# A change to a kernel

A Trainium2 kernel in raw Bass. Each change is traced through the code before it is run; then its result is given, and at the end why.

## The inputs

From the reference program:

~~~python
kernel_name = 'mk_perceiver_d1_seqx_r4_843d24'
~~~

The reference program's inputs, by name, type and shape:

~~~text
x: float32 [32, 64, 256]
ctx_768: float32 [32, 1601, 192]
L0_xattn_Wq: float32 [256, 1024]
L0_xattn_Wkv: float32 [192, 2048]
L0_xattn_Wproj: float32 [1024, 256]
L0_xattn_bproj: float32 [256]
L0_attn_W_in: float32 [1024, 256]
L0_attn_conv_w: float32 [512, 4]
L0_attn_conv_b: float32 [512]
L0_attn_W_xproj: float32 [33, 512]
L0_attn_A_log: float32 [16]
L0_attn_D_param: float32 [512]
L0_attn_W_out: float32 [256, 512]
L0_ffn_gW1: float32 [256, 256]
L0_ffn_gb1: float32 [256]
L0_ffn_gW2: float32 [8, 256]
L0_ffn_gb2: float32 [8]
L0_ffn_eW1: float32 [8, 1024, 256]
L0_ffn_eb1: float32 [8, 1024]
L0_ffn_eW2: float32 [8, 256, 1024]
L0_ffn_eb2: float32 [8, 256]
~~~

## The kernel

This version passes the check below. Parts that the changes do not touch are left out, as marked.

~~~python
from contextlib import ExitStack
import numpy as np
import concourse.bass as bass
from concourse import mybir
F32 = mybir.dt.float32
F16 = mybir.dt.float16
ALU = mybir.AluOpType
ACT = mybir.ActivationFunctionType
AX_X = mybir.AxisListType.X
P = 128
B, T, C = 32, 64, 256
J, CTX = 1601, 192
H, DK = 16, 64
HP = H // 2
PAIR_TOK = 2 * T
NPAIR = B // 2
JT = J // P
JR = J - JT * P
JN = JT + 1
C1 = CTX - P
SCALE = DK ** -0.5
EPS = 1e-5
DI, DS, DC = 512, 16, 4
# ... lines 24 to 28 left out
def bank(psum, i, n=512):
    return psum[:, 512 * i:512 * i + n]
class LayerNorm:
    def __init__(self, nc, ctx, tag, X, ident, psum, xT, nhalf, xn=None):
        def sb(name, shape):
            return ctx.enter_context(nc.sbuf_tensor(f"{tag}_{name}", shape, F32))
        def sem(name):
            return ctx.enter_context(nc.semaphore(f"{tag}_{name}"))
        self.X, self.ident, self.psum, self.xT, self.nhalf = X, ident, psum, xT, nhalf
        self.stats = sb("stats", [P, NPAIR, 6])
        self.diff = sb("diff", [P, NPAIR])
        self.var = sb("var", [P, NPAIR])
        self.mean = sb("mean", [P, NPAIR])
        self.rstd = sb("rstd", [P, NPAIR])
        self.xn = xn if xn is not None else sb("xn", [P, NPAIR, C])
        self.stats_done = sem("stats_done")
        self.var_done = sem("var_done")
        self.rstd_done = sem("rstd_done")
        self.wrapped = sem("wrapped")
        self.normed = sem("normed")
        self.turned = sem("turned")
        self.kept = sem("kept")
    def statistics(self, dve):
        st = self.stats
        with dve.Fori(0, NPAIR // 8) as i:
            for u in range(8):
                n = i * 8 + u
                dve.bn_stats(st[:, bass.ds(n, 1), :].rearrange("p a s -> p (a s)"),
                             self.X[:, bass.ds(n, 1), :].rearrange("p a c -> p (a c)")).then_inc(self.stats_done, 1)
        dve.wait_ge(self.stats_done, NPAIR)
        dve.tensor_tensor(self.diff[:, :], st[:, :, 1], st[:, :, 4], ALU.subtract).then_inc(self.stats_done, 1)
        dve.tensor_tensor(self.mean[:, :], st[:, :, 1], st[:, :, 4], ALU.add).then_inc(self.stats_done, 1)
        dve.tensor_tensor(self.var[:, :], st[:, :, 2], st[:, :, 5], ALU.add).then_inc(self.stats_done, 1)
        dve.wait_ge(self.stats_done, NPAIR + 1)
        dve.scalar_tensor_tensor(self.rstd[:, :], self.diff[:, :], 0.25, self.diff[:, :], ALU.mult,
                                 ALU.mult).then_inc(self.stats_done, 1)
        dve.wait_ge(self.stats_done, NPAIR + 4)
        dve.tensor_scalar(self.mean[:, :], self.mean[:, :], 0.5, None, ALU.mult).then_inc(self.stats_done, 1)
        dve.scalar_tensor_tensor(self.diff[:, :], self.var[:, :], 1.0 / C, self.rstd[:, :], ALU.mult,
                                 ALU.add).then_inc(self.stats_done, 1)
        dve.wait_ge(self.stats_done, NPAIR + 6)
        dve.tensor_scalar(self.var[:, :], self.diff[:, :], EPS, None, ALU.add).then_inc(self.var_done, 1)
    def vector(self, dve):
        self.statistics(dve)
        dve.wait_ge(self.rstd_done, 1)
        for n in range(NPAIR):
            dve.tensor_scalar(self.xn[:, n, :], self.X[:, n, :], self.mean[:, n:n + 1], self.rstd[:, n:n + 1],
                              ALU.subtract, ALU.mult).then_inc(self.normed, 1)
    def gpsimd(self, pool):
        pool.wait_ge(self.var_done, 1)
        pool.tensor_tensor(self.rstd[:, :], self.var[:, :], self.nhalf[:, :], ALU.pow).then_inc(self.rstd_done, 1)
    def turn(self, pe, g):
        pe.wait_ge(self.normed, 2 * g + 2)
        if g >= 4:
            pe.wait_ge(self.kept, g - 3)
# ... lines 84 to 87 left out
        ins.then_inc(self.turned, 1)
    def keep(self, act, g):
        act.wait_ge(self.turned, g + 1)
        act.activation(self.xT[:, :, 2 * g * P:(2 * g + 2) * P].rearrange("p k (n t) -> p k n t", n=2),
                       bank(self.psum, 4 + g % 4).rearrange("p (n k t) -> p k n t", n=2, k=2),
                       ACT.Copy).then_inc(self.kept, 1)
# ... lines 94 to 101 left out
        half = Q0[:, :, :, :].rearrange("p s b n -> p (s b n)")
# ... lines 103 to 128 left out
def build(nc, a, out):
    with ExitStack() as top:
        def sem(name):
            return top.enter_context(nc.semaphore(name))
        def tensor_in(ctx):
            def sb(name, shape, dt=F32):
                return ctx.enter_context(nc.sbuf_tensor(name, shape, dt))
            return sb
        sb = tensor_in(top)
        psum = top.enter_context(nc.psum_tensor("psum", [P, 8 * 512], F32))
        X = sb("X", [P, NPAIR, C])
        ident = sb("ident", [P, P])
        nhalf = sb("nhalf", [P, NPAIR])
        xT = sb("xT", [P, 2, B * T + 2 * PAIR_TOK])
        XS = nc.dram_tensor("x_rows", (B * T, C), F32, kind="Internal").ap()
        with ExitStack() as mid:
            Q0 = tensor_in(mid)("Q0", [P, 4, 2, H * T], F16)
            ss = StateSpaceWeights(Q0, sem)
            attention(nc, a, sem, tensor_in, psum, X, ident, nhalf, xT, Q0, ss)
            state_space(nc, a, sem, tensor_in, psum, X, ident, nhalf, xT, XS, ss)
        experts(nc, a, out, sem, tensor_in, psum, X, ident, nhalf, xT)
# ... lines 150 to 156 stand in the diff
        qT = sb("qT", [P, HP, 2, PAIR_TOK], F16)
        Q = [Q0, sb("Q1", [P, 4, 2, H * T], F16)]
        yN = [sb(f"yN{i}", [P, JN, 2 * CTX], F16) for i in range(2)]
        yT = [sb(f"yT{i}", [P, 3, J + 1], F16) for i in range(2)]
# ... lines 161 to 169 stand in the diff
        Oh = [sb(f"Oh{i}", [P, 3 * P], F16) for i in range(2)]
        OT = sb("OT", [P, HP, 2, 3, P], F16)
        R = [sb(f"R{i}", [P, 2, 4, PAIR_TOK], F16) for i in range(2)]
        mx = sb("mx", [P, 4])
        nb = sb("nb", [P, 2])
        den = sb("den", [P, 4])
        rden = sb("rden", [P, 4])
        bpr = sb("bpr", [P, C])
# ... lines 178 to 193 stand in the diff
        psM = bank(psum, 7)
        wk_flat = WkD[:, :, :, :, :].rearrange("p w g h n -> p w (g h n)")
        CUTS = HP // 2
        def fold_bank(n):
            return bank(psum, 4 + n % 3).rearrange("p (g c) -> p g c", c=C)
# ... lines 199 to 204 left out
        piece_cut = sem("piece_cut")
        pad_set = sem("halves_padded")
        scored = sem("scored")
        maxed = sem("maxed")
        biased = sem("biased")
        expd = sem("expd")
# ... lines 211 to 218 stand in the diff
        o_hi = sem("o_hi")
        o_kept = sem("o_kept")
        o_turned = [sem(f"o_turned{i}") for i in range(2)]
        valued = sem("valued")
# ... lines 223 to 232 left out
        NT = 16 * NPAIR
        BEHIND = 2
        def place(G):
            p, t = divmod(G, 16)
            b, tt = divmod(t, HP)
# ... lines 238 to 246 left out
        def _(sp):
            def load(K):
                be, part = divmod(K, PIECES)
                s, done = stage[K % RING], loaded[K % RING]
                yt, yn = a["ctxT"][be], a["ctxN"][be]
                if K >= RING:
                    sp.wait_ge(piece_cut, K - RING + 1)
                if part < 2:
                    cols = half_cols(part)
                    sp.dma_start(s[:, 0:cols.stop - cols.start], yt[0:P, cols]).then_inc(done, 16)
                elif part < 4:
                    cols = half_cols(part)
                    sp.dma_start(s[0:C1, 0:cols.stop - cols.start], yt[P:CTX, cols]).then_inc(done, 16)
                    sp.dma_start(s[C1:P, 0:cols.stop - cols.start], yt[P:CTX, cols]).then_inc(done, 16)
                elif part < 7:
                    m = 4 * (part - 4)
# ... lines 263 to 275 stand in the diff
            sp.dma_start(Wpr, a["Wproj"].rearrange("(g p) n -> p g n", p=P)).then_inc(wpr_in, 16)
# ... lines 277 to 285 stand in the diff
                if p:
                    sp.wait_ge(valued, 2 * (p - 1) + tt // 4 + 1)
                sp.dma_start_transpose(OT[:, tt, b, :, :], Oh[G % 2][:, :]).then_inc(o_turned[G % 2], 16)
            for G in range(NT + BEHIND + 1):
                if G < NT:
# ... lines 291 to 302 stand in the diff
                    if G == B * PIECES - PIECES - 2:
                        sp.wait_ge(scored, 2 * 16 * (NPAIR - 1))
                    n = G - (B * PIECES - PIECES - 2)
# ... lines 306 to 308 left out
        def _(pool):
            def cut(K):
                be, part = divmod(K, PIECES)
                s, N_, T_ = stage[K % RING], yN[be % 2], yT[be % 2]
                if be == 1 and part == 4:
                    pool.wait_ge(wvp_done, CUTS)
                if be >= 2 and part == 0:
                    pool.wait_ge(scored, 2 * HP * (be - 1))
                if be >= 2 and part == 4:
                    pool.wait_ge(summed, HP * (be - 1))
                pool.wait_ge(loaded[K % RING], loaded_by(K))
                if part < 4:
                    cols = half_cols(part)
                    v = s[:, 0:cols.stop - cols.start]
                    if part < 2:
                        pool.tensor_copy(T_[:, 0, cols], v).then_inc(hi_cut, 1)
                        pool.wait_ge(hi_cut, K + 1)
                        pool.tensor_tensor(T_[:, 2, cols], v, T_[:, 0, cols], ALU.subtract).then_inc(piece_cut, 1)
# ... lines 327 to 333 stand in the diff
                    pool.tensor_copy(N_[0:r, m:m + w, 0:CTX], v).then_inc(hi_cut, 1)
# ... lines 335 to 342 stand in the diff
            for G in range(NT):
                p, t = divmod(G, 16)
                if t == 8:
                    if p == 0:
# ... lines 347 to 374 stand in the diff
                    for h2 in range(2):
                        for w in range(2):
                            ins = pe.matmul(ps[:, (2 * c + h2) * P:(2 * c + h2 + 1) * P],
                                            WkD[:, w, g, h2, c * P:(c + 1) * P], qT[:, g, h2, :],
                                            start=(w == 0), stop=(w == 1))
                ins.then_inc(qk_done, 1)
            def score(G):
                p, t, b, tt = place(G)
                if tt == 0:
                    pe.wait_ge(piece_cut, PIECES * (G // HP) + 4)
                if t == 0:
# ... lines 386 to 396 stand in the diff
                b = G // HP % 2
                if G % HP == 0:
                    pe.wait_ge(piece_cut, PIECES * (G // HP + 1))
                if G:
# ... lines 401 to 408 stand in the diff
                    ins = pe.matmul(psO[:, 0:CTX], lT[G % 2][0:k, n, :], yN[b][0:k, n, 0:CTX], start=False, stop=(n == JN - 1))
                ins.then_inc(summed, 1)
            def values(n):
                p, half = divmod(n, 2)
                for i in range(2):
                    pe.wait_ge(o_turned[i], 8 * (16 * p + HP + 4 * half + 4))
                for j in range(4):
                    g = 4 * half + j
                    for i, (s, w, part) in enumerate([(0, 0, 0), (2, 0, 0), (0, 1, 0), (1, 0, 1), (1, 1, 1)]):
                        for h2 in range(2):
                            cols = slice(h2 * DK, h2 * DK + DK)
                            ins = pe.matmul(psM[cols, j * P:(j + 1) * P].rearrange("p (b t) -> p b t", b=2),
# ... lines 421 to 432 left out
            def turn_rows(g):
                pe.wait_ge(ln.normed, 2 * g + 2)
# ... lines 435 to 437 left out
                ins.then_inc(ln.turned, 1)
            def turn_next(g):
                pe.wait_ge(ln2.normed, 2 * g + 2)
                if g == 0:
                    pe.wait_ge(expd, NT)
                if g >= 4:
                    pe.wait_ge(ln2.kept, g - 3)
# ... lines 445 to 449 left out
                ins.then_inc(ln2.turned, 1)
            def fold(n):
# ... lines 452 to 457 left out
                for j in range(2):
# ... lines 459 to 461 left out
                    else:
                        for s in range(2):
                            pe.matmul(ps[:, j, 0:P], WvS[:, g, s, :], ident[:, :], start=(s == 0), stop=(s == 1))
                        for h2 in range(2):
                            cols = slice(h2 * DK, h2 * DK + DK)
                            for rows in (slice(0, C1), slice(C1, P)):
                                ins = pe.matmul(ps[rows, j, P + h2 * DK:P + h2 * DK + DK], WvS[:, g, 2, cols], ident[:, cols],
                                                start=True, stop=True)
# ... lines 470 to 478 stand in the diff
                if g in (0, 3):
                    pe.wait_ge(q_kept, g // 3 + 1)
                if g >= 4:
                    pe.wait_ge(qk_lo, g - 3)
                qk_group(g, bank(psum, (2 + g) % 4))
            for G in range(NT + BEHIND + 5):
                p, t = divmod(G, 16)
                if G < NT:
                    score(G)
                if BEHIND <= G < NT + BEHIND:
                    gather(G - BEHIND)
                for g in {NT + 1: range(4), NT + 3: range(4, 7), NT + 6: range(7, 8)}.get(G, ()):
# ... lines 491 to 496 left out
                if t == 4 and p:
                    if p + 1 < NPAIR:
                        pe.wait_ge(qk_lo, HP * (p + 1) + 2)
# ... lines 500 to 504 left out
                if t == 12 and p % 2 == 0 and p + 2 < NPAIR:
                    pe.wait_ge(qk_lo, HP * (p + 2))
                    turn_rows(p // 2 + 1)
                if t == 15 and G < NT:
# ... lines 509 to 515 stand in the diff
                if t in STEPS and p + 1 < NPAIR:
# ... lines 517 to 523 stand in the diff
                        pe.wait_ge(q_kept, 2 * p + 2 + i)
                    else:
                        pe.wait_ge(qk_lo, HP * (p + 1) + i - 2)
                        if t == 5 and p:
# ... lines 528 to 533 left out
        def _(act):
            def q_copy(n, ps=psM):
                half = n % 2
                act.wait_ge(q_done, n + 1)
                for h2 in range(2):
                    rows = slice(DK * h2, DK * h2 + DK)
                    ins = act.activation(qT[rows, 4 * half:4 * half + 4, h2, :], ps[rows, :].rearrange("p (g t) -> p g t", g=4),
                                         ACT.Copy)
                ins.then_inc(q_hi, 1)
            def qk_high(n, ps=psM):
                p, g = divmod(n, HP)
                act.wait_ge(qk_done, n + 1)
                for c in range(2):
                    ins = act.activation(Q[p % 2][:, c, :, 2 * g * T:(2 * g + 2) * T].rearrange("p b (h t) -> p h b t", h=2),
                                         ps[:, 2 * c * P:(2 * c + 2) * P].rearrange("p (h b t) -> p h b t", h=2, b=2),
                                         ACT.Copy)
# ... lines 550 to 558 stand in the diff
                act.wait_ge(recip, G + 1)
                act.activation(Olo[:, :], psO[:, CTX:2 * CTX], ACT.Copy, scale=rden[:, G % 4:G % 4 + 1]).then_inc(olo_kept, 1)
            def o_high(G):
                act.wait_ge(normed, G + 1)
                if G >= 2:
                    act.wait_ge(o_turned[G % 2], 16 * (G // 2))
                act.activation(Oh[G % 2][:, 0:CTX], psT[:, 0:CTX], ACT.Copy).then_inc(o_hi, 1)
            def r_high(n):
                act.wait_ge(valued, n + 1)
                if n >= 2:
                    act.wait_ge(projected, n - 1)
                act.activation(R[n % 2][:, 0, :, :], psM.rearrange("p (g t) -> p g t", g=4), ACT.Copy).then_inc(r_hi, 1)
            def keep_next(g):
# ... lines 572 to 589 stand in the diff
                qk_high(g, bank(psum, (2 + g) % 4))
            for G in range(NT + BEHIND + 5):
                p, t = divmod(G, 16)
                if G < NT:
                    exponentials(G)
                if BEHIND + 1 <= G < NT + BEHIND + 1:
                    o_high(G - BEHIND - 1)
                for g in {NT + 2: range(4), NT + 3: range(4, 7), NT + 6: range(7, 8)}.get(G, ()):
                    keep_next(g)
                if BEHIND <= G < NT + BEHIND:
                    sum_low(G - BEHIND)
                if G < 2:
                    for n in range(CUTS * G, CUTS * G + CUTS):
# ... lines 603 to 608 stand in the diff
                    r_high(2 * p)
                if t in STEPS and p + 1 < NPAIR:
                    i = STEPS.index(t)
                    if i < 2:
                        q_copy(2 * p + 2 + i)
                    else:
                        qk_high(HP * (p + 1) + i - 2)
        @block.vector
        def _(dve):
            def q_low(n, ps=psM):
                half = n % 2
                dve.wait_ge(q_hi, n + 1)
                for h2 in range(2):
                    rows, other = slice(DK * h2, DK * h2 + DK), slice(DK - DK * h2, P - DK * h2)
                    ins = dve.tensor_tensor(qT[other, 4 * half:4 * half + 4, h2, :], ps[rows, :].rearrange("p (g t) -> p g t", g=4),
                                            qT[rows, 4 * half:4 * half + 4, h2, :], ALU.subtract)
                ins.then_inc(q_kept, 1)
            def qk_low(n, ps=psM):
                p, g = divmod(n, HP)
                dve.wait_ge(qk_hi, n + 1)
                for c in range(2):
                    hi, lo = (Q[p % 2][:, s, :, 2 * g * T:(2 * g + 2) * T].rearrange("p b (h t) -> p h b t", h=2)
                              for s in (c, 2 + c))
                    ins = dve.tensor_tensor(lo, ps[:, 2 * c * P:(2 * c + 2) * P].rearrange("p (h b t) -> p h b t", h=2, b=2),
                                            hi, ALU.subtract)
# ... lines 634 to 640 stand in the diff
                dve.tensor_scalar(nb[:, G % 2:G % 2 + 1], mx[:, m:m + 1], mx[:, m + 1:m + 2], -SCALE,
# ... lines 642 to 650 stand in the diff
            def normalise(G):
                dve.wait_ge(olo_kept, G + 1)
                if G:
                    dve.wait_ge(o_kept, G)
                dve.scalar_tensor_tensor(psT[:, 0:CTX], psO[:, 0:CTX], rden[:, G % 4:G % 4 + 1], Olo[:, :], ALU.mult,
                                         ALU.add).then_inc(normed, 1)
            def o_low(G):
                o = Oh[G % 2]
                dve.wait_ge(o_hi, G + 1)
                dve.tensor_tensor(o[:, CTX:2 * P], psT[:, P:CTX], o[:, P:CTX], ALU.subtract)
                dve.tensor_tensor(o[:, 2 * P:], psT[:, 0:P], o[:, 0:P], ALU.subtract).then_inc(o_kept, 1)
            def r_low(n):
                dve.wait_ge(r_hi, n + 1)
                dve.tensor_tensor(R[n % 2][:, 1, :, :], psM.rearrange("p (g t) -> p g t", g=4), R[n % 2][:, 0, :, :],
                                  ALU.subtract).then_inc(r_kept, 1)
# ... lines 666 to 694 stand in the diff
                w = slice(512 * g, 512 * g + 512)
                dve.wait_ge(wk_hi, g // 4 + 1)
                dve.tensor_tensor(wk_flat[:, 1, w], Wk32[:, w], wk_flat[:, 0, w], ALU.subtract).then_inc(wk_lo, 1)
            def fold_low(n):
# ... lines 699 to 711 stand in the diff
            for g in range(HP):
                qk_low(g, bank(psum, (2 + g) % 4))
            for G in range(NT + BEHIND + 5):
# ... lines 715 to 720 stand in the diff
                    o_low(G - BEHIND - 1)
                if G == NT + 1:
                    dve.wait_ge(ln2.rstd_done, 1)
                    dve.wait_ge(lo_kept, NT)
                    dve.wait_ge(scored, 2 * NT)
                    dve.wait_ge(summed, NT - 1)
                    next_rows(range(8))
                if G == NT + 3:
                    next_rows(range(8, NPAIR - 1))
                if BEHIND <= G < NT + BEHIND:
                    normalise(G - BEHIND)
                if G < 2:
                    for n in range(CUTS * G, CUTS * G + CUTS):
# ... lines 734 to 743 stand in the diff
                        q_low(2 * p + 2 + i)
                    else:
                        qk_low(HP * (p + 1) + i - 2)
                if t == 6 and p:
                    dve.wait_ge(projected, 2 * p)
                    dve.wait_ge(x_biased, p)
# ... lines 750 to 760 stand in the diff
    x_by_step = sem("x_by_step")
    x_stored = sem("x_stored")
    Dp, eA, ss_in = ss.Dp, ss.eA, ss.loaded
    GB = P // DS
    NG = B // GB
# ... lines 766 to 769 left out
    with ExitStack() as ctx:
        sb = tensor_in(ctx)
        xD = sb("xD", [P, KD, B * T])
# ... lines 773 to 783 left out
        with ExitStack() as cs:
# ... lines 785 to 809 left out
            PARTS = (slice(0, NG - 1), slice(NG - 1, NG))
            pad_set = sem("pad_set")
            block = cs.enter_context(nc.Block())
            @block.sync
            def _(sp):
                sp.dma_start(XS.rearrange("(n p) c -> p n c", p=P), X[:, :, :]).then_inc(x_stored, 16)
                by_batch = a["sel"].rearrange("(h t b) s m -> h b t s m", h=2, b=GB)
                for h in range(2):
                    for b in range(GB):
                        lo = 64 * h + 8 * b
                        sp.dma_start(sel[lo:lo + 8, :, :], by_batch[h, b]).then_inc(sel_in, 16)
                sp.wait_ge(x_stored, 16)
                rows = XS.rearrange("(b q j) c -> j b q c", q=T // 4, j=4)
                for j in range(4):
                    sp.dma_start(X[32 * j:32 * j + 32, :, :], rows[j]).then_inc(x_by_step, 16)
            def low(engine, g, tiles):
# ... lines 826 to 832 left out
            def _(pe):
# ... lines 834 to 866 left out
                def spread_dbl(part):
                    gs = PARTS[part]
                    for q in range(3):
                        for b in range(GB):
                            lo = (GB - 1 - b) * DS
# ... lines 872 to 898 left out
            def _(act):
                act.wait_ge(ss_in, 128)
                act.wait_ge(pad_set, 1)
# ... lines 902 to 913 left out
                def dt_exponential(part):
                    cols = slice(PARTS[part].start * T, PARTS[part].stop * T)
                    act.wait_ge(dt_step, 16 * part + 1)
                    act.activation(w[1][:, cols], w[0][:, cols], ACT.Exp).then_inc(dt_exp, 1)
                def decays(part):
                    gs = PARTS[part]
                    act.wait_ge(dt_step, 16 * part + 16)
                    act.activation(dec[:, gs, :].rearrange("p g t -> p (g t)"), w[4][:, gs.start * T:gs.stop * T], ACT.Exp,
                                   scale=-1.0).then_inc(dt_exp, 1)
# ... lines 923 to 968 left out
            def _(dve):
# ... lines 970 to 975 left out
                def small_low(g):
                    dve.wait_ge(xd_hi, g + 1)
                    hi, lo = (xd[:, h, g, :, :].rearrange("p b t -> p (b t)") for h in range(2))
# ... lines 979 to 1049 left out
        h2 = [sb(f"h2_{g}", [P, DI]) for g in range(NG)]
# ... lines 1051 to 1080 left out
        def _(dve):
# ... lines 1082 to 1093 left out
            def add(p):
# ... lines 1095 to 1117 left out
        def _(act):
# ... lines 1119 to 1123 left out
            for t in range(T):
                for g in range(NG):
                    act.wait_ge(clipped, NG * t + g + 1)
                    act.activation(h1[g][:, :], hs[g][(t + 1) % 2][:, :], ACT.Copy,
                                   scale=dec[:, g, t:t + 1]).then_inc(h1_done, 1)
# ... lines 1129 to 1205 left out
def experts(nc, a, out, sem, tensor_in, psum, X, ident, nhalf, xT):
    NQ = T // 4
    with ExitStack() as ctx:
        sb = tensor_in(ctx)
# ... lines 1210 to 1216 left out
        hT = sb("hT", [P, B * T])
# ... lines 1218 to 1257 left out
        def cut(pool, st, j):
# ... lines 1259 to 1262 left out
            hi, lo = (v[st % 2][:, 4 * j:4 * j + 4, :].rearrange("p (k u) n -> p k (u n)", k=2) for v in (whi, wlo))
# ... lines 1264 to 1280 left out
        with ExitStack() as cs:
# ... lines 1282 to 1288 left out
            xn = W1[0][:, :, :].rearrange("p t n -> p (t n)")[:, 0:NPAIR * C].rearrange("p (n c) -> p n c", c=C)
# ... lines 1290 to 1294 left out
            ln = LayerNorm(nc, cs, "ln3", X, ident, psum, xT, nhalf, xn)
# ... lines 1296 to 1409 left out
        def mixed_out(st, u):
            s, cols = st % 4, slice(16 * u, 16 * u + 16)
# ... lines 1412 to 1435 left out
        def _(pe):
# ... lines 1437 to 1477 left out
            def apply2(ob, q):
                Q, r = divmod(q, 2)
# ... lines 1480 to 1549 left out
        def _(dve):
# ... lines 1551 to 1553 left out
            def add(ob, Q):
# ... lines 1555 to 1559 left out
            def gate_rows(q):
                rows = slice(32 * q, 32 * q + 32)
# ... lines 1562 to 1574 left out
def kernel(**inputs):
# ... lines 1576 to 1581 left out
    WkS = np.zeros((2, DK, HP, 2, 2 * P), np.float32)
    WvS = np.zeros((2, DK, HP, 3, P), np.float32)
    for h2 in range(2):
# ... lines 1585 to 1623 left out
~~~

## The check

Each version is built for the chip and then run in the instruction-level simulator with its race detector on. The run must end, and the outputs must be finite and agree with the reference within bounds. A version can fail by a data race, a semaphore race, a deadlock, NaN or inf, wrong values, a read of memory that it has not written, or a refusal by the build. The simulator fills memory that was never written with NaN and refuses most reads of bytes that still belong to an earlier tile. The race detector takes semaphore waits and drains, with what follows from them, as order. Queue order serves between TensorE's matmuls and transposes, except in the row-tile case below; on another engine it does not order a compute instruction's write after an earlier compute instruction's read, whatever the distance. It also counts as data races, when nothing orders them, two engines on one PSUM bank and 32-partition quadrant, reads included; two matmuls from different row tiles of one tiling mode into one bank and quadrant; and two Pool instructions in which different Q7 cores both read or both write the same 16 partitions, the cores being counted from each operand's start partition. A wait on an engine's compute instruction covers its earlier compute instructions. Most reads of SBUF or PSUM bytes last written under another tensor's name are refused, padding included.

## Change 1, to the kernel above

~~~diff
--- before.py
+++ after.py
@@ -150,7 +150,8 @@
 def attention(nc, a, sem, tensor_in, psum, X, ident, nhalf, xT, Q0, ss):
     with ExitStack() as ctx:
         sb = tensor_in(ctx)
-        Wq = sb("Wq", [P, 2, H * DK])
+        Wq16 = sb("Wq16", [P, 2, 2, H * DK], F16)
+        xh = sb("xh", [P, 2, 2, 2 * PAIR_TOK], F16)
         WkD = sb("WkD", [P, 2, HP, 2, 2 * P], F16)
         Wv16 = sb("Wv16", [P, 2, HP, 2, P], F16)
         Wp16 = sb("Wp16", [P, 2, HP, C], F16)
@@ -161,9 +162,11 @@
         JH = 801
         PIECES, RING = 8, 3
         stage = [sb(f"stage{i}", [P, JH]) for i in range(RING)]
-        prob = sb("prob", [P, J])
-        ph = sb("ph", [P, JN * P], F16)
-        pl = sb("pl", [P, JN * P], F16)
+        xT_flat = xT[:, :, :].rearrange("p k t -> p (k t)")
+        halves = xT_flat[:, B * T + 2 * PAIR_TOK:].bitcast(F16)
+        prob = [xT_flat[:, 0:J], sb("prob", [P, J])[:, :]]
+        ph = [halves[:, 0:JN * P], sb("ph", [P, JN * P], F16)[:, :]]
+        pl = [halves[:, JN * P:2 * JN * P], sb("pl", [P, JN * P], F16)[:, :]]
         hT = [sb(f"hT{i}", [P, JN, P], F16) for i in range(2)]
         lT = [sb(f"lT{i}", [P, JN, P], F16) for i in range(2)]
         Olo = sb("Olo", [P, CTX])
@@ -178,16 +181,22 @@
         Wk32 = Q[1][:, :, :, :].rearrange("p s b n -> p (s b n)").bitcast(F32)
         WvS = Wk32[:, 0:HP * 3 * P].rearrange("p (g s n) -> p g s n", g=HP, s=3)
         Wpr = yN[1][:, :, :].rearrange("p n c -> p (n c)")[:, 0:2 * HP * C].bitcast(F32).rearrange("p (g c) -> p g c", g=HP)
+        Wq32 = OT[:, :, :, :, :].rearrange("p g b s n -> p (g b s n)").bitcast(F32)[:, 0:2 * H * DK].rearrange("p (k n) -> p k n", k=2)
         xn = xT[:, :, B * T:]
         ln = LayerNorm(nc, ctx, "ln1", X, ident, psum, xT, nhalf, xn)
+        shift = sb("shift", [P, NPAIR])
+        shifted = sem("shifted")
         ln2 = LayerNorm(nc, ctx, "ln2", X, ident, psum, xT, nhalf, xn)
         XN2 = [v.bitcast(F32)[:, 0:9 * C].rearrange("p (n c) -> p n c", c=C)
                for v in (yN[0][:, :, :].rearrange("p n c -> p (n c)"), yT[0][:, :, :].rearrange("p s j -> p (s j)"))]
-        x_in, w_in, wk_in, bias_in = sem("x_in"), sem("w_in"), sem("wk_in"), sem("bias_in")
+        x_in, x_rest, w_in, wk_in, bias_in = sem("x_in"), sem("x_rest"), sem("w_in"), [sem("wk_in0"), sem("wk_in1")], sem("bias_in")
+        wq_hi, wq_lo, rows_hi, rows_kept = sem("wq_hi"), sem("wq_lo"), sem("rows_hi"), sem("rows_kept")
         half_set, wk_hi, wk_lo, x_biased = sem("half_set"), sem("wk_hi"), sem("wk_lo"), sem("x_biased")
         wpr_in, wvs_in = sem("wpr_in"), sem("wvs_in")
         wvp_done, wvp_hi, wvp_kept = sem("wvp_done"), sem("wvp_hi"), sem("wvp_kept")
-        psS = psum[:, 0:2048]
+        SB = 223
+        psS = psum[:, SB:SB + J]
+        CHUNKS = [(max(0, 512 * c - SB), min(J, 512 * (c + 1) - SB)) for c in range(4)]
         psP = bank(psum, 4, C)
         psT = bank(psum, 5)
         psO = bank(psum, 6)
@@ -211,8 +220,8 @@
         recip = sem("recip")
         hi_kept = sem("hi_kept")
         lo_kept = sem("lo_kept")
-        hi_turned = sem("hi_turned")
-        lo_turned = sem("lo_turned")
+        hi_turned = [sem(f"hi_turned{i}") for i in range(2)]
+        lo_turned = [sem(f"lo_turned{i}") for i in range(2)]
         summed = sem("summed")
         olo_kept = sem("olo_kept")
         normed = sem("normed")
@@ -263,13 +272,15 @@
                     sp.dma_start(s[:, 0:4 * CTX].rearrange("p (m c) -> p m c", c=CTX), yn[:, m:m + 4, :]).then_inc(done, 16)
                 else:
                     sp.dma_start(s[0:JR, 0:CTX], a["ctxR"][be]).then_inc(done, 16)
-            sp.dma_start(X[:, :, :], a["x"].rearrange("(n p) c -> p n c", p=P)).then_inc(x_in, 16)
+            rows = a["x"].rearrange("(n p) c -> p n c", p=P)
+            sp.dma_start(X[:, 0:2, :], rows[:, 0:2, :]).then_inc(x_in, 16)
+            sp.dma_start(Wq32, a["Wq"].rearrange("(k p) n -> p k n", p=P)).then_inc(w_in, 16)
             sp.dma_start(ident[:, :], a["ident"]).then_inc(x_in, 16)
             Wk4 = Wk32.rearrange("p (g h n) -> p g h n", g=HP, h=2)
-            for h2 in range(2):
-                for rows in (slice(0, DK), slice(DK, P)):
-                    sp.dma_start(Wk4[rows, :, h2, :], a["WkS"][h2 * DK:(h2 + 1) * DK, :, h2, :]).then_inc(wk_in, 16)
-            sp.dma_start(Wq[:, :, :], a["Wq"].rearrange("(k p) n -> p k n", p=P)).then_inc(w_in, 16)
+            for g in (0, 4):
+                for h2 in range(2):
+                    for half in (slice(0, DK), slice(DK, P)):
+                        sp.dma_start(Wk4[half, g:g + 4, h2, :], a["WkS"][h2 * DK:(h2 + 1) * DK, g:g + 4, h2, :]).then_inc(wk_in[g // 4], 16)
             for K in range(RING):
                 load(K)
             sp.dma_start(bpr[:, :], a["bproj"].partition_broadcast(P)).then_inc(bias_in, 16)
@@ -277,9 +288,10 @@
             load(RING)
             sp.wait_ge(wk_lo, HP)
             sp.dma_start(WvS, a["WvS"]).then_inc(wvs_in, 16)
+            sp.dma_start(X[:, 2:, :], rows[:, 2:, :]).then_inc(x_rest, 16)
             for K in range(RING + 1, PIECES + 2):
                 load(K)
-            sp.wait_ge(pad_set, 2)
+            sp.wait_ge(pad_set, 4)
             def turn_o(G):
                 p, t, b, tt = place(G)
                 sp.wait_ge(o_kept, G + 1)
@@ -291,12 +303,12 @@
                     if G >= 2:
                         sp.wait_ge(summed, G - 1)
                     sp.wait_ge(hi_kept, G + 1)
-                    sp.dma_start_transpose(hT[G % 2][:, :, :], ph[:, :]).then_inc(hi_turned, 16)
+                    sp.dma_start_transpose(hT[G % 2][:, :, :], ph[G % 2]).then_inc(hi_turned[G % 2], 16)
                 if G > BEHIND:
                     turn_o(G - BEHIND - 1)
                 if G < NT:
                     sp.wait_ge(lo_kept, G + 1)
-                    sp.dma_start_transpose(lT[G % 2][:, :, :], pl[:, :]).then_inc(lo_turned, 16)
+                    sp.dma_start_transpose(lT[G % 2][:, :, :], pl[G % 2]).then_inc(lo_turned[G % 2], 16)
                 if G + PIECES + 2 < B * PIECES:
                     load(G + PIECES + 2)
                 elif G < NT - 4:
@@ -327,7 +339,10 @@
                     else:
                         pool.tensor_copy(T_[:, 1, cols], v).then_inc(hi_cut, 1)
                         pool.wait_ge(hi_cut, K + 1)
-                        pool.tensor_tensor(T_[0:C1, 1, cols], v[0:C1, :], T_[0:C1, 1, cols], ALU.subtract).then_inc(piece_cut, 1)
+                        low = slice(C1, P) if part == 2 else slice(0, C1)
+                        pool.tensor_tensor(T_[low, 1, cols], v[low, :], T_[low, 1, cols], ALU.subtract).then_inc(piece_cut, 1)
+                        if part == 2:
+                            pool.wait_ge(piece_cut, K + 1)
                 else:
                     m, w, r = 4 * (part - 4), (4, 4, 4, 1)[part - 4], JR if part == 7 else P
                     v = s[0:r, 0:w * CTX].rearrange("p (m c) -> p m c", c=CTX)
@@ -335,8 +350,10 @@
                     pool.wait_ge(hi_cut, K + 1)
                     pool.tensor_tensor(N_[0:r, m:m + w, CTX:], v, N_[0:r, m:m + w, 0:CTX], ALU.subtract).then_inc(piece_cut, 1)
             pool.wait_ge(half_set, 1)
-            ln.gpsimd(pool)
-            pool.wait_ge(wk_lo, HP)
+            def factor(norm, n, cols):
+                pool.wait_ge(norm.var_done, n)
+                pool.tensor_tensor(norm.rstd[:, cols], norm.var[:, cols], nhalf[:, cols], ALU.pow).then_inc(norm.rstd_done, 1)
+            factor(ln, 1, slice(0, 2))
             for K in range(PIECES):
                 cut(K)
             cut(PIECES)
@@ -347,28 +364,26 @@
                         pool.wait_ge(bias_in, 16)
                     pool.wait_ge(ln.normed, 2 * (p // 2) + 2)
                     pool.tensor_tensor(X[:, p, :], X[:, p, :], bpr[:, :], ALU.add).then_inc(x_biased, 1)
+                if G == 7:
+                    factor(ln, 2, slice(2, NPAIR))
                 if G == NT - 6:
-                    pool.wait_ge(ln2.var_done, 1)
-                    pool.tensor_tensor(ln2.rstd[:, 0:NPAIR - 1], ln2.var[:, 0:NPAIR - 1], nhalf[:, 0:NPAIR - 1],
-                                       ALU.pow).then_inc(ln2.rstd_done, 1)
+                    factor(ln2, 1, slice(0, NPAIR - 1))
                 pool.wait_ge(hi_kept, G + 1)
-                if G:
-                    pool.wait_ge(lo_turned, 16 * G)
-                pool.tensor_tensor(pl[:, 0:J], prob[:, :], ph[:, 0:J], ALU.subtract).then_inc(lo_kept, 1)
+                if G >= 2:
+                    pool.wait_ge(lo_turned[G % 2], 16 * (G // 2))
+                pool.tensor_tensor(pl[G % 2][:, 0:J], prob[G % 2], ph[G % 2][:, 0:J], ALU.subtract).then_inc(lo_kept, 1)
                 if G + PIECES + 1 < B * PIECES:
                     cut(G + PIECES + 1)
-            pool.wait_ge(ln2.var_done, 2)
-            pool.tensor_tensor(ln2.rstd[:, NPAIR - 1:], ln2.var[:, NPAIR - 1:], nhalf[:, NPAIR - 1:],
-                               ALU.pow).then_inc(ln2.rstd_done, 1)
+            factor(ln2, 2, slice(NPAIR - 1, NPAIR))
         @block.tensor
         def _(pe):
             def q_half(pair, half, ps=psM):
                 for g in range(4):
-                    for k in range(2):
+                    for n, (w, x, k) in enumerate([(0, 0, 0), (0, 0, 1), (0, 1, 0), (0, 1, 1), (1, 0, 0), (1, 0, 1)]):
                         ins = pe.matmul(ps[:, g * P:(g + 1) * P],
-                                        Wq[:, k, (4 * half + g) * P:(4 * half + g + 1) * P],
-                                        xT[:, k, pair * PAIR_TOK:(pair + 1) * PAIR_TOK],
-                                        start=(k == 0), stop=(k == 1))
+                                        Wq16[:, w, k, (4 * half + g) * P:(4 * half + g + 1) * P],
+                                        xh[:, x, k, pair % 2 * PAIR_TOK:(pair % 2 + 1) * PAIR_TOK],
+                                        start=(n == 0), stop=(n == 5))
                 ins.then_inc(q_done, 1)
             def qk_group(g, ps=psM):
                 for c in range(2):
@@ -386,11 +401,16 @@
                     pe.wait_ge(qk_lo, HP * (p + 1))
                 if G:
                     pe.wait_ge(expd, G)
+                for c in (0, 3, 1, 2):
+                    lo, hi = CHUNKS[c]
+                    rows = slice(0, C1) if c < 2 else slice(C1, P)
+                    pe.matmul(psS[:, lo:hi], Q[p % 2][rows, 3, b, tt * P:(tt + 1) * P], yT[b][rows, 1, lo:hi],
+                              start=True, stop=False)
                 for c in range(4):
-                    lo, hi = 512 * c, min(J, 512 * (c + 1))
-                    for n, (q, y) in enumerate([(0, 0), (1, 1), (0, 2), (2, 0), (3, 1)]):
+                    lo, hi = CHUNKS[c]
+                    for n, (q, y) in enumerate([(0, 0), (1, 1), (0, 2), (2, 0)]):
                         ins = pe.matmul(psS[:, lo:hi], Q[p % 2][:, q, b, tt * P:(tt + 1) * P],
-                                        yT[b][:, y, lo:hi], start=(n == 0), stop=(n == 4))
+                                        yT[b][:, y, lo:hi], start=False, stop=(n == 3))
                     if c in (1, 3):
                         ins.then_inc(scored, 1)
             def gather(G):
@@ -401,8 +421,8 @@
                     pe.wait_ge(normed, G)
                 else:
                     pe.wait_ge(wvp_kept, 2 * CUTS)
-                pe.wait_ge(hi_turned, 16 * (G + 1))
-                pe.wait_ge(lo_turned, 16 * (G + 1))
+                pe.wait_ge(hi_turned[G % 2], 16 * (G // 2 + 1))
+                pe.wait_ge(lo_turned[G % 2], 16 * (G // 2 + 1))
                 for n in range(JN):
                     k = P if n < JT else JR
                     pe.matmul(psO[:, 0:2 * CTX], hT[G % 2][0:k, n, :], yN[b][0:k, n, :], start=(n == 0), stop=False)
@@ -470,9 +490,9 @@
                 ins.then_inc(wvp_done, 1)
             pe.wait_ge(x_in, 32)
             turn_rows(0)
-            pe.wait_ge(ln.kept, 1)
-            pe.wait_ge(w_in, 16)
+            pe.wait_ge(rows_kept, 1)
             for half in range(2):
+                pe.wait_ge(wq_lo, half + 1)
                 q_half(0, half, bank(psum, half))
             for g in range(HP):
                 pe.wait_ge(wk_lo, g + 1)
@@ -509,7 +529,7 @@
                     if p + 1 < NPAIR:
                         pe.wait_ge(qk_lo, HP * (p + 2))
                         if p % 2 == 0 and p + 2 < NPAIR:
-                            pe.wait_ge(ln.kept, p // 2 + 2)
+                            pe.wait_ge(rows_kept, p // 2 + 2)
                     else:
                         pe.wait_ge(r_kept, 2 * p)
                     values(2 * p)
@@ -517,7 +537,7 @@
                     i = STEPS.index(t)
                     if i == 0:
                         pe.wait_ge(qk_lo, HP * (p + 1))
-                        pe.wait_ge(ln.kept, (p + 1) // 2 + 1)
+                        pe.wait_ge(rows_kept, (p + 1) // 2 + 1)
                         if p:
                             pe.wait_ge(r_kept, 2 * p - 1)
                     elif i < 3:
@@ -550,9 +570,9 @@
                 ins.then_inc(qk_hi, 1)
             def exponentials(G):
                 act.wait_ge(biased, G + 1)
-                if G:
-                    act.wait_ge(lo_kept, G)
-                act.activation(prob[:, :], psS[:, 0:J], ACT.Exp, bias=nb[:, G % 2:G % 2 + 1], scale=SCALE,
+                if G >= 2:
+                    act.wait_ge(lo_kept, G - 1)
+                act.activation(prob[G % 2], psS, ACT.Exp, bias=nb[:, G % 2:G % 2 + 1], scale=SCALE,
                                accum_out=den[:, G % 4:G % 4 + 1]).then_inc(expd, 1)
             def sum_low(G):
                 act.wait_ge(summed, G + 1)
@@ -572,18 +592,31 @@
                 act.wait_ge(ln2.turned, g + 1)
                 act.activation(xT[:, :, 2 * g * P:(2 * g + 2) * P].rearrange("p k (n t) -> p k n t", n=2),
                                bank(psum, g % 4).rearrange("p (n k t) -> p k n t", n=2, k=2), ACT.Copy).then_inc(ln2.kept, 1)
+            def normal_rows(g):
+                act.wait_ge(shifted, 1)
+                act.wait_ge(ln.turned, g)
+                for n in range(2):
+                    pair = 2 * g + n
+                    act.activation(xn[:, n, :], X[:, pair, :], ACT.Identity, bias=shift[:, pair:pair + 1],
+                                   scale=ln.rstd[:, pair:pair + 1]).then_inc(ln.normed, 1)
             def keep_rows(g):
                 act.wait_ge(ln.turned, g + 1)
-                act.activation(xT[:, :, 2 * g * P:(2 * g + 2) * P].rearrange("p k (n t) -> p k n t", n=2),
-                               psM.rearrange("p (n k t) -> p k n t", n=2, k=2), ACT.Copy).then_inc(ln.kept, 1)
+                act.activation(xh[:, 0, :, :].rearrange("p k (n t) -> p k n t", n=2),
+                               psM.rearrange("p (n k t) -> p k n t", n=2, k=2), ACT.Copy).then_inc(rows_hi, 1)
             def fold_high(n):
                 act.wait_ge(wvp_done, n + 1)
                 act.activation(folded(0, n), fold_bank(n), ACT.Copy).then_inc(wvp_hi, 1)
-            act.wait_ge(wk_in, 64)
+            act.wait_ge(w_in, 16)
             for half in range(2):
+                w = slice(512 * half, 512 * half + 512)
+                act.activation(Wq16[:, 0, :, w], Wq32[:, :, w], ACT.Copy).then_inc(wq_hi, 1)
+            def wk_high(half):
                 w = slice(2048 * half, 2048 * half + 2048)
+                act.wait_ge(wk_in[half], 64)
                 act.activation(wk_flat[:, 0, w], Wk32[:, w], ACT.Copy).then_inc(wk_hi, 1)
+            wk_high(0)
             keep_rows(0)
+            wk_high(1)
             for half in range(2):
                 q_copy(half, bank(psum, half))
             for g in range(HP):
@@ -603,6 +636,8 @@
                         fold_high(n)
                 if t == 4 and p:
                     r_high(2 * p - 1)
+                if t == 11 and p % 2 == 0 and p + 2 < NPAIR:
+                    normal_rows(p // 2 + 1)
                 if t == 12 and p % 2 == 0 and p + 2 < NPAIR:
                     keep_rows(p // 2 + 1)
                 if t == 15 and G < NT:
@@ -634,7 +669,7 @@
                 ins.then_inc(qk_lo, 1)
             def maximum(G):
                 m = 2 * (G % 2)
-                for n, (lo, hi) in enumerate([(0, 1024), (1024, J)]):
+                for n, (lo, hi) in enumerate([(0, JH), (JH, J)]):
                     dve.wait_ge(scored, 2 * G + n + 1)
                     dve.tensor_reduce(mx[:, m + n:m + n + 1], psS[:, lo:hi], AX_X, ALU.max).then_inc(maxed, 1)
                 dve.wait_ge(maxed, 2 * G + 2)
@@ -642,9 +677,9 @@
                                   ALU.max, ALU.mult).then_inc(biased, 1)
             def high(G):
                 dve.wait_ge(expd, G + 1)
-                if G:
-                    dve.wait_ge(hi_turned, 16 * G)
-                dve.tensor_copy(ph[:, 0:J], prob[:, :]).then_inc(hi_kept, 1)
+                if G >= 2:
+                    dve.wait_ge(hi_turned[G % 2], 16 * (G // 2))
+                dve.tensor_copy(ph[G % 2][:, 0:J], prob[G % 2]).then_inc(hi_kept, 1)
             def reciprocal(G):
                 dve.wait_ge(expd, G + 1)
                 dve.reciprocal(rden[:, G % 4:G % 4 + 1], den[:, G % 4:G % 4 + 1]).then_inc(recip, 1)
@@ -666,29 +701,44 @@
             def next_stats(pair):
                 dve.wait_ge(x_added, pair + 1)
                 dve.bn_stats(ln2.stats[:, pair, :], X[:, pair, :]).then_inc(ln2.stats_done, 1)
-            def next_factors(cols, done):
-                st = ln2.stats
-                diff, var, mean, rstd = (v[:, cols] for v in (ln2.diff, ln2.var, ln2.mean, ln2.rstd))
-                dve.wait_ge(ln2.stats_done, done)
-                dve.tensor_tensor(diff, st[:, cols, 1], st[:, cols, 4], ALU.subtract).then_inc(ln2.stats_done, 1)
-                dve.tensor_tensor(mean, st[:, cols, 1], st[:, cols, 4], ALU.add).then_inc(ln2.stats_done, 1)
-                dve.tensor_tensor(var, st[:, cols, 2], st[:, cols, 5], ALU.add).then_inc(ln2.stats_done, 1)
-                dve.wait_ge(ln2.stats_done, done + 1)
-                dve.scalar_tensor_tensor(rstd, diff, 0.25, diff, ALU.mult, ALU.mult).then_inc(ln2.stats_done, 1)
-                dve.wait_ge(ln2.stats_done, done + 4)
-                dve.tensor_scalar(mean, mean, 0.5, None, ALU.mult).then_inc(ln2.stats_done, 1)
-                dve.scalar_tensor_tensor(diff, var, 1.0 / C, rstd, ALU.mult, ALU.add).then_inc(ln2.stats_done, 1)
-                dve.wait_ge(ln2.stats_done, done + 6)
-                dve.tensor_scalar(var, diff, EPS, None, ALU.add).then_inc(ln2.var_done, 1)
+            def factors(norm, cols, done):
+                st = norm.stats
+                diff, var, mean, rstd = (v[:, cols] for v in (norm.diff, norm.var, norm.mean, norm.rstd))
+                dve.wait_ge(norm.stats_done, done)
+                dve.tensor_tensor(diff, st[:, cols, 1], st[:, cols, 4], ALU.subtract).then_inc(norm.stats_done, 1)
+                dve.tensor_tensor(mean, st[:, cols, 1], st[:, cols, 4], ALU.add).then_inc(norm.stats_done, 1)
+                dve.tensor_tensor(var, st[:, cols, 2], st[:, cols, 5], ALU.add).then_inc(norm.stats_done, 1)
+                dve.wait_ge(norm.stats_done, done + 1)
+                dve.scalar_tensor_tensor(rstd, diff, 0.25, diff, ALU.mult, ALU.mult).then_inc(norm.stats_done, 1)
+                dve.wait_ge(norm.stats_done, done + 4)
+                dve.tensor_scalar(mean, mean, 0.5, None, ALU.mult).then_inc(norm.stats_done, 1)
+                dve.scalar_tensor_tensor(diff, var, 1.0 / C, rstd, ALU.mult, ALU.add).then_inc(norm.stats_done, 1)
+                dve.wait_ge(norm.stats_done, done + 6)
+                dve.tensor_scalar(var, diff, EPS, None, ALU.add).then_inc(norm.var_done, 1)
             def next_rows(pairs):
                 for pair in pairs:
                     dve.tensor_scalar(XN2[pair // 9][:, pair % 9, :], X[:, pair, :], ln2.mean[:, pair:pair + 1],
                                       ln2.rstd[:, pair:pair + 1], ALU.subtract, ALU.mult).then_inc(ln2.normed, 1)
-            def normal_rows(g):
-                if g:
-                    dve.wait_ge(ln.turned, g)
+            def row_stats(pairs):
+                for pair in pairs:
+                    dve.bn_stats(ln.stats[:, pair, :], X[:, pair, :]).then_inc(ln.stats_done, 1)
+            def rows_low(g):
+                dve.wait_ge(rows_hi, g + 1)
+                hi, lo = (xh[:, h, :, :].rearrange("p k (n t) -> p k n t", n=2) for h in range(2))
+                dve.tensor_tensor(lo, psM.rearrange("p (n k t) -> p k n t", n=2, k=2), hi, ALU.subtract).then_inc(rows_kept, 1)
+            def wq_low(half):
+                w = slice(512 * half, 512 * half + 512)
+                dve.wait_ge(wq_hi, half + 1)
+                dve.tensor_tensor(Wq16[:, 1, :, w], Wq32[:, :, w], Wq16[:, 0, :, w], ALU.subtract).then_inc(wq_lo, 1)
+            def row_shifts():
+                dve.wait_ge(ln.rstd_done, 2)
+                cols = slice(2, NPAIR)
+                dve.scalar_tensor_tensor(shift[:, cols], ln.mean[:, cols], -1.0, ln.rstd[:, cols], ALU.mult,
+                                         ALU.mult).then_inc(shifted, 1)
+            def first_rows():
+                dve.wait_ge(ln.rstd_done, 1)
                 for n in range(2):
-                    pair = 2 * g + n
+                    pair = n
                     dve.tensor_scalar(xn[:, n, :], X[:, pair, :], ln.mean[:, pair:pair + 1], ln.rstd[:, pair:pair + 1],
                                       ALU.subtract, ALU.mult).then_inc(ln.normed, 1)
             def wk_low(g):
@@ -699,13 +749,19 @@
                 dve.wait_ge(wvp_hi, n + 1)
                 dve.tensor_tensor(folded(1, n), fold_bank(n), folded(0, n), ALU.subtract).then_inc(wvp_kept, 1)
             dve.memset(nhalf[:, :], -0.5).then_inc(half_set, 1)
-            dve.memset(ph[:, J:], 0.0).then_inc(pad_set, 1)
-            dve.memset(pl[:, J:], 0.0).then_inc(pad_set, 1)
+            for v in ph + pl:
+                dve.memset(v[:, J:], 0.0).then_inc(pad_set, 1)
             dve.wait_ge(x_in, 32)
-            ln.statistics(dve)
-            dve.wait_ge(ln.rstd_done, 1)
-            normal_rows(0)
-            for g in range(HP):
+            row_stats(range(2))
+            factors(ln, slice(0, 2), 2)
+            wq_low(0)
+            first_rows()
+            wq_low(1)
+            for g in range(4):
+                wk_low(g)
+                if g == 0:
+                    rows_low(0)
+            for g in range(4, HP):
                 wk_low(g)
             q_low(0, bank(psum, 0))
             q_low(1, bank(psum, 1))
@@ -715,6 +771,12 @@
                 p, t = divmod(G, 16)
                 if G < NT:
                     maximum(G)
+                    if G == 6:
+                        factors(ln, slice(2, NPAIR), NPAIR + 6)
+                    if G == 8:
+                        row_shifts()
+                    if G == NT - 8:
+                        factors(ln2, slice(0, NPAIR - 1), NPAIR - 1)
                     high(G)
                     reciprocal(G)
                 if BEHIND + 1 <= G < NT + BEHIND + 1:
@@ -734,10 +796,14 @@
                         fold_low(n)
                 if t == 4 and p:
                     r_low(2 * p - 1)
-                if t == 11 and p % 2 == 0 and p + 2 < NPAIR:
-                    normal_rows(p // 2 + 1)
+                if t == 12 and p % 2 == 0 and p + 2 < NPAIR:
+                    rows_low(p // 2 + 1)
                 if t == 15 and G < NT:
                     r_low(2 * p)
+                if 2 <= G < 6:
+                    if G == 2:
+                        dve.wait_ge(x_rest, 16)
+                    row_stats(range(4 * G - 6, min(4 * G - 2, NPAIR)))
                 if t in STEPS and p + 1 < NPAIR:
                     i = STEPS.index(t)
                     if i < 2:
@@ -750,11 +816,9 @@
                     dve.tensor_tensor(X[:, p - 1, :], psP, X[:, p - 1, :], ALU.add).then_inc(x_added, 1)
                 if t == 7 and 0 < p < NPAIR:
                     next_stats(p - 1)
-                if G == NT - 8:
-                    next_factors(slice(0, NPAIR - 1), NPAIR - 1)
                 if G == NT + 6:
                     next_stats(NPAIR - 1)
-                    next_factors(slice(NPAIR - 1, NPAIR), NPAIR + 6)
+                    factors(ln2, slice(NPAIR - 1, NPAIR), NPAIR + 6)
                     dve.wait_ge(ln2.rstd_done, 2)
                     next_rows(range(NPAIR - 1, NPAIR))
 def state_space(nc, a, sem, tensor_in, psum, X, ident, nhalf, xT, XS, ss):
~~~

### Trace

1. The hunks, in order.
 - Tensors: Wq becomes Wq16 (f16 high/low) plus `xh`. Slot 0 of `prob`, `ph`, `pl` moves into `xT`. Wq32 is a view of OT. `shift` and several semaphores are added.
 - PSUM: `psS` starts at column 223, with CHUNKS.
 - sp: x is loaded in two parts, Wk in two sets, transposes use per-slot semaphores, `pad_set` goes to 4.
 - pool: part 2 takes its low in rows 64:128 and gains a wait. `factor` replaces `ln.gpsimd`. The `wk_lo` wait goes.
 - pe: f16 `q_half`, and a 64-row low product in `score`. `rows_kept` replaces `ln.kept`.
 - act: `normal_rows`, `wk_high`, a new `keep_rows`, and a two-deep `prob`.
 - dve: split at JH, `factors`, `row_stats`, `rows_low`, `wq_low`, `row_shifts`, `first_rows`.

2. Space per partition, in bytes.
 - Outer: X 16384, ident 512, nhalf 64, xT 18432, Q0 16384, making 51776.
 - Attention: Wq16 8192, xh 2048, WkD 16384, Wv16 8192, Wp16 8192, qT 4096, Q1 16384, yN 19968, yT 19224, stage 9612, prob 6404, ph and pl 6656, hT and lT 13312, Olo 768, Oh 1536, OT 12288, R 4096, small ones 56, bpr 1024, two norms 1280, shift 64.
 - The sum is 211552. Padding to 32 bytes adds about 220. The Trainium skill's SBUF page gives about 208 KiB usable, 212992. It fits by about 1.2 KB.

3. Do the views in xT overlap? xT is flat 4608 floats. `prob[0]` is 0..1601. `halves` starts at 2304, and 3328 f16 end at float 3968. `xn` covers 2048..2304 and 4352..4608. All are disjoint. `q_half` no longer reads xT, so the early users are gone.

4. At the end `keep_next` writes 0..2048 and 2304..4352, over slot 0. Its chain is `ln2.turned`, then `ln2.normed`, then DVE, which had waited `lo_kept, NT` and `summed, NT - 1`. The latter includes gather(254), which waited for hi_turned[0] and lo_turned[0] at 16*128. So the DMA reads of ph[0] and pl[0] and the Pool reads of prob[0] are complete.

5. Double buffering.
 - `high(G)` waits `hi_turned[G % 2]` at 16*(G//2). For G=2 that is 16, transpose 0; for G=255 it is 16*127, transpose 253.
 - `gather(G)` waits 16*(G//2+1), its own. A slot's next transpose follows `hi_kept`, whose producer waited for the previous one, so no two increments mix on one semaphore.
 - `exponentials(G)` waits `lo_kept, G - 1`. Pool's lo(G-2) had waited hi_kept G-1, so both readers of prob[G%2] are done.
 - nb[G%2] is rewritten by maximum(G) after DVE waited `expd` G-1 in high(G-2).

6. Score chunks: (0,289), (289,801), (801,1313), (1313,1601). In PSUM these are columns 223..512, 512..1024, 1024..1536, 1536..1824, one bank each.
 - `start=True` clears the bank on all quadrants (M=128), and the four later products accumulate over the same columns.
 - Values: for columns below 801 rows 0:64 of T_[:,1] now hold the high, and chunks 0 and 1 take Q slot 3 with rows 0:64. Above 801 the high stays in rows 64:128 and chunks 2 and 3 use those. The (1,1) product still sums high and low either way. Dropped is only low times low. `half_cols` is in omitted lines; JH = 801 is its stage width.

7. Do different row tiles meet in one bank? Chunks 0 and 1 use row tile 0 in banks 0 and 1; 3 and 2 use row tile 64 in banks 3 and 2. No bank sees both tiles of the 64-row mode. The following matmuls are 128-row, another mode, and the Trainium skill's TensorE page says MATMULs complete in program order.
 - `maximum` reads 0:801 after the increment at c=1: banks 0 and 1, while PE goes on in 2 and 3.

8. Pool part 2 subtracts on partitions 64:128, where cores count from 64. `wait_ge(hi_cut, K + 1)` precedes it and `wait_ge(piece_cut, K + 1)` follows, so no other core's instruction overlaps. The removed `wk_lo` wait: cuts write yT and yN; Wk32 lives in Q1, Wq32 in OT, and Wpr in yN[1] stays behind `wvp_done`. Nothing printed depended on it.

9. Start order, deadlock?
 - DVE does stats of 0:2, `factors`, then `wq_low(0)` (needs w_in through act), then `first_rows` (Pool's factor). PE turns, act does `wk_high(0)` then `keep_rows(0)`, and DVE does `wk_low(0)` then `rows_low(0)`. `wk_low(4)` needs `wk_hi` 2, issued after keep_rows. No cycle arises.
 - wk_in[half] gets 4 DMAs, 64. x_in gets 2, 32. pad_set gets 4.

10. Counts. `stats_done`: 2 rows, plus 6, is 8; row_stats for G=2..5 covers 2..6, 6..10, 10..14, 14..16, adding 14, to 22 = NPAIR+6. ln2: 15, then 21, then 22. `ln2` factors now run earlier in G=248, but next_stats(14) ran at G=247.

11. `normal_rows(1)` at G=11 needs `shifted`, set by DVE at G=8 after `rstd_done` 2. Pool gives that before its G=7 subtraction from `var_done` 2, made at DVE G=6. That closes forward. `shift` is read only for pairs 2 and up, which `row_shifts` writes. X[2:] arrived before `row_stats` through `x_rest`. Pool's bias add waits `ln.normed`, which now covers the act reads; DVE's two increments precede act's through `shifted`.

12. `xh` reuse: keep_rows(p//2+1) at t=12 follows `ln.turned`, issued after PE waited `qk_lo, HP*(p+2)`, so q_half(p+1) is finished. psM is released by `rows_kept, p // 2 + 2` before values(2*p), after both act and DVE have read it; those two are ordered by `rows_hi`. Slot `pair % 2` matches keep_rows, which writes an even pair and the next.

13. Wq32 in OT: DVE and act reads precede the first `turn_o`, which waits `o_kept`, a later DVE increment; DVE had waited `wq_hi` 2. Precision: three f16 products drop only low times low, at about 2^-22. Low parts of small weights lose some bits as subnormals, still near 1e-6 relative.

14. No fault was found. The riskiest access is the slot 0 storage inside xT, overwritten by `keep_next`; `dve.wait_ge(summed, NT - 1)` with `lo_kept, NT` closes it. Next come the 64-row products, closed by one row tile per bank, and the thin space. A pass is expected.

Verdict before the run: it passes the check (chance of passing: 86 in 100).

### Result

The version passed the check. It also gave the right result on a Trainium2 chip.

## Why change 1 passed

A near version failed with a semaphore race:

~~~text
SemaphoreRace: PE (I-4926) waits for semaphore $148 hi_turned >= 16, which can be met by SP (I-89) (incremented it to 16) and also by SP (I-96) (incremented it to 32): on hardware the wait may pass after either.
~~~

From that version to this one:

~~~diff
--- before.py
+++ after.py
@@ -221,6 +221,6 @@
         hi_kept = sem("hi_kept")
         lo_kept = sem("lo_kept")
-        hi_turned = sem("hi_turned")
-        lo_turned = sem("lo_turned")
+        hi_turned = [sem(f"hi_turned{i}") for i in range(2)]
+        lo_turned = [sem(f"lo_turned{i}") for i in range(2)]
         summed = sem("summed")
         olo_kept = sem("olo_kept")
@@ -304,10 +304,10 @@
                         sp.wait_ge(summed, G - 1)
                     sp.wait_ge(hi_kept, G + 1)
-                    sp.dma_start_transpose(hT[G % 2][:, :, :], ph[G % 2]).then_inc(hi_turned, 16)
+                    sp.dma_start_transpose(hT[G % 2][:, :, :], ph[G % 2]).then_inc(hi_turned[G % 2], 16)
                 if G > BEHIND:
                     turn_o(G - BEHIND - 1)
                 if G < NT:
                     sp.wait_ge(lo_kept, G + 1)
-                    sp.dma_start_transpose(lT[G % 2][:, :, :], pl[G % 2]).then_inc(lo_turned, 16)
+                    sp.dma_start_transpose(lT[G % 2][:, :, :], pl[G % 2]).then_inc(lo_turned[G % 2], 16)
                 if G + PIECES + 2 < B * PIECES:
                     load(G + PIECES + 2)
@@ -371,5 +371,5 @@
                 pool.wait_ge(hi_kept, G + 1)
                 if G >= 2:
-                    pool.wait_ge(lo_turned, 16 * (G - 1))
+                    pool.wait_ge(lo_turned[G % 2], 16 * (G // 2))
                 pool.tensor_tensor(pl[G % 2][:, 0:J], prob[G % 2], ph[G % 2][:, 0:J], ALU.subtract).then_inc(lo_kept, 1)
                 if G + PIECES + 1 < B * PIECES:
@@ -422,6 +422,6 @@
                 else:
                     pe.wait_ge(wvp_kept, 2 * CUTS)
-                pe.wait_ge(hi_turned, 16 * (G + 1))
-                pe.wait_ge(lo_turned, 16 * (G + 1))
+                pe.wait_ge(hi_turned[G % 2], 16 * (G // 2 + 1))
+                pe.wait_ge(lo_turned[G % 2], 16 * (G // 2 + 1))
                 for n in range(JN):
                     k = P if n < JT else JR
@@ -679,5 +679,5 @@
                 dve.wait_ge(expd, G + 1)
                 if G >= 2:
-                    dve.wait_ge(hi_turned, 16 * (G - 1))
+                    dve.wait_ge(hi_turned[G % 2], 16 * (G // 2))
                 dve.tensor_copy(ph[G % 2][:, 0:J], prob[G % 2]).then_inc(hi_kept, 1)
             def reciprocal(G):
~~~

The easiest place to break was the completion count of the transposes once `ph` and `pl` became two deep. In the passing kernel before the change, `high` waited `hi_turned` at `16 * G` before refilling the single `ph`. So transpose G-1 had landed before transpose G could be issued, and one semaphore was enough.

With `if G >= 2`, `high(1)` waits for no transpose, so transposes 0 and 1 can both be in flight. The near version kept one `hi_turned` for both. Its message names PE's wait for 16 and two SP increments, to 16 and to 32: likely `gather(0)` against transposes 0 and 1.

Here `.then_inc(hi_turned[G % 2], 16)` gives each slot its own count. Transpose G+2 follows `hi_kept` from `high(G+2)`, which first waited `16 * ((G+2) // 2)`, that is, for transpose G. It also follows `summed` G+1, hence `gather(G)`. `lo_turned` has the same form, with Pool's wait.

The message states the ambiguity. The Trainium skill's DMA page gives the reason: each engine posts its own +1, so a later DMA's early increments can fill an earlier count, and each in-flight slot needs its own semaphore.

The trace in hindsight. The forecast was right. Step 5 decided it: "no two increments mix on one semaphore" is the property that the near version lacked. Its numbers recount: G=2 waits 16 for transpose 0, and G=255 waits 16*127, which is reached at transpose 253.

The space sum of 211552, the chunk bounds, the `stats_done` totals of 8 and 22, and the `xT` offsets all recount.

Step 6 rested partly on the left-out `half_cols`, and its claim that only low times low is dropped rests on weight layouts not printed; the check settles that the result stays within bounds. Step 12 leaned on left-out lines of `turn_rows`. The result also settles the thin space of step 2 and the row tiles of step 7.

To carry over. When a DMA target or source goes from one buffer to two, check whether the old reuse wait was also what kept one DMA in flight per semaphore. If two can now be in flight, look for one semaphore per slot, with its waits recounted as G // 2.
